# A change to a kernel

A Trainium2 kernel in raw Bass. Each change is traced through the code before it is run; then its result is given, and at the end why.

## The inputs

The reference program's inputs, by name, type and shape:

~~~text
L0_attn_x: float32 [8, 512, 128]
L0_ffn_weight: float32 [128, 128]
L1_attn_w_qkv: float32 [3072, 128]
L1_attn_w_out: float32 [128, 1024]
L1_attn_b_out: float32 [128]
L1_attn_ln_g: float32 [64]
L1_attn_ln_b: float32 [64]
L1_attn_w1: float32 [16, 64]
L1_attn_b1: float32 [16]
L1_attn_w2: float32 [1, 16]
L1_attn_b2: float32 [1]
L1_ffn_attn_norm_w: float32 [128]
L1_ffn_ffn_norm_w: float32 [128]
L1_ffn_wq: float32 [128, 128]
L1_ffn_wk: float32 [32, 128]
L1_ffn_wv: float32 [32, 128]
L1_ffn_wo: float32 [128, 128]
L1_ffn_gate_w: float32 [8, 128]
L1_ffn_expert_w: float32 [8, 128, 128]
~~~

## The kernel

This version passes the check below. Parts that the changes do not touch are left out, as marked.

~~~python
import concourse.bass as bass
from concourse import mybir
from contextlib import ExitStack
FP32 = mybir.dt.float32
BF16 = mybir.dt.bfloat16
ALU = mybir.AluOpType
ACT = mybir.ActivationFunctionType
AX = mybir.AxisListType
B, S, D = 8, 512, 128
R = 4
SEG = 64
TILES = B * R
CT = 8
CHUNKS = TILES // CT
DH, HEADS = 64, 16
PROJ = 16
TOP_K = 32
NSEL = 2 * TOP_K + 2
LOWEST = -3e38
HD4, KV4, NE = 8, 4, 8
KVD = KV4 * HD4
# ... lines 22 to 28 stand in the diff
RMS_EPS = 1e-6
LN_EPS = 1e-5
ROUND = 12582912.0
POS = 7.0
NEG = -8.0
class Phase:
    def __init__(self, nc, ctx, tag=""):
        self.nc, self.ctx, self.tag, self.all_sems = nc, ctx, tag, []
    def sb(self, name, shape, dt=FP32):
        return self.ctx.enter_context(self.nc.sbuf_tensor(self.tag + name, shape, dt))
    def ps(self, name, shape, dt=FP32):
        return self.ctx.enter_context(self.nc.psum_tensor(self.tag + name, shape, dt))
    def sem(self, name):
        self.all_sems.append(self.nc.alloc_semaphore(name=self.tag + name))
        return self.all_sems[-1]
    def close(self):
        self.nc.clear_and_free_semaphores(self.all_sems)
        self.nc.all_engine_barrier()
    def sems(self, names):
        return {n: self.sem(n) for n in names.split()}
def dilated_and_ternary_phase(nc, top, dram):
    with ExitStack() as ctx:
        ph = Phase(nc, ctx, "a_")
        sm = ph.sems(
            "loaded_first loaded zeroed ones eps ident_bf "
# ... lines 54 to 61 left out
        chunks = range(CHUNKS)
        flat = lambda a: a.rearrange("p t d -> p (t d)")
        x_in = [ph.sem(f"x_in{c}") for c in chunks]
        tiles = [slice(CT * c, CT * c + CT) for c in chunks]
        X = [top.X[:, tiles[c], :] for c in chunks]
        n = [top.N3[:, tiles[c], :] for c in chunks]
# ... lines 68 to 79 left out
        mv = {s: small(f"mv_{s}", 2) for s in st}
# ... lines 81 to 92 left out
        scale = ph.sb("scale", [128, 1])
# ... lines 94 to 98 left out
        done = [c + 1 for c in chunks]
# ... lines 100 to 106 left out
        with nc.Block() as block:
            @block.sync
            def _(sp):
                for loads, sem in ((FIRST, "loaded_first"), (OTHERS, "loaded")):
                    for name, dst in loads:
                        sp.dma_start(dst[:], dram[name]).then_inc(sm[sem], 16)
            @block.vector
            def _(dve):
                def moments(src, c, s):
                    for t in range(CT):
                        last = nc.vector.bn_stats(st[s][c][:, t, :], src(t))
                    last.then_inc(sm[s + "stats"], 1)
                    dve.wait_ge(sm[s + "stats"], done[c])
                    for t in range(CT):
                        last = nc.vector.bn_aggr(mv[s][c][:, t, :], st[s][c][:, t, :])
                    last.then_inc(sm[s + "mv"], 1)
# ... lines 123 to 149 left out
                def mean_weights():
                    dve.wait_ge(sm["loaded"], 16 * len(OTHERS))
                    nc.vector.tensor_reduce(
                        top.w_qmeanT[:, :], top.w_qkvT[:, 0:HEADS * DH].rearrange("p (h d) -> p d h", h=HEADS),
                        AX.X, ALU.add).then_inc(sm["mean_w"], 1)
# ... lines 155 to 172 left out
                def norm1(c):
                    dve.wait_ge(sm["s1_std"], done[c])
                    nc.vector.reciprocal(rs1[c][:, :], std1[c][:, :]).then_inc(sm["s1_rstd"], 1)
# ... lines 176 to 179 left out
                def sums(c):
                    dve.wait_ge(sm["s1_E"], done[c])
                    nc.vector.tensor_reduce(den[c][:, :], expS[c][:, :, :], AX.X, ALU.add).then_inc(sm["s1_sum"], 1)
# ... lines 183 to 193 left out
                def add1(c):
                    dve.wait_ge(sm["s1_ostd"], done[c])
                    nc.vector.reciprocal(ors1[c][:, :], ostd1[c][:, :]).then_inc(sm["s1_orstd"], 1)
# ... lines 197 to 312 left out
            def _(act):
# ... lines 314 to 321 left out
                def normalise1(c):
                    act.wait_ge(sm["s1_norm"], done[c])
                    for t in range(CT):
                        last = nc.scalar.activation(n[c][:, t, :], X[c][:, t, :], ACT.Identity,
                                                    bias=nb1[c][:, t:t + 1], scale=rs1[c][:, t:t + 1])
# ... lines 327 to 329 left out
                def exponential(c):
                    act.wait_ge(sm["zeroed"], done[c])
                    act.wait_ge(sm["s1_scores"], done[c])
                    for a in range(2):
                        seg = slice(SEG * a, SEG * a + SEG)
                        last = nc.scalar.activation(expS[c][seg, :, seg], PS[c][seg, :, seg], ACT.Exp,
                                                    scale=float(D) ** -0.5)
# ... lines 337 to 351 left out
                def normalise3(c):
                    act.wait_ge(sm["s3_qnorm"], done[c])
                    for t in range(CT):
                        last = nc.scalar.activation(z[c][:, t, :], PS[c][:, t, 0:DH], ACT.Identity,
                                                    bias=qnb[c][:, t:t + 1], scale=qrs[c][:, t:t + 1])
# ... lines 357 to 403 left out
            def _(pe):
# ... lines 405 to 408 left out
                def mm(out, lhsT, rhs, start=True, stop=True):
                    return nc.tensor.matmul(out, lhsT, rhs, start=start, stop=stop)
# ... lines 411 to 472 left out
                def gate(c):
                    pe.wait_ge(sm["s3_H"], done[c])
                    pe.wait_ge(sm["ones"], done[c] + 1)
                    for t in range(CT):
                        last = mm(PS[c][:, 0, PROJ * t:PROJ * t + PROJ], HT[c][:, D * t:D * t + D], top.w1T[:, :])
                    last.then_inc(sm["s3_pre"], 1)
# ... lines 479 to 487 left out
def gated_attention_phase(nc, top, dram):
    with ExitStack() as ctx:
        ph = Phase(nc, ctx, "b_")
        sm = ph.sems(
            "scores_psum scores_row top8 replaced mask_row zeroed tok_psum tok mask_bf exp_gate gate_den gate rank_psum rank_sub "
            "rank rank_rows_psum rank_rows rank_wide selT plain sel gather_psum nonsel bars gathered "
            "qk_psum qk_out qk_out_a v_psum v_out c_psum c_out yuc_psum yu_copy yu dy "
            "dots_psum diag_d diag_a dmax dmax0 centred probs em dsum den rden probs_n blocks "
            "O_psum O_out Y_psum Y")
# ... lines 497 to 504 left out
        gate = ph.sb("gate", [128, R, B])
# ... lines 506 to 521 left out
        PT = [top.O4[:, HEADS * Q:HEADS * Q + HEADS, :] for Q in range(NQ)]
# ... lines 523 to 525 left out
        HALF = HEADS // 4
        place = lambda h: h % 2 * (HEADS // 2) + h // 2
        bcast = lambda a, n: a.rearrange("p (t o) -> p t o", o=1).broadcast_to([128, a.shape[1], n])
        with nc.Block() as block:
# ... lines 530 to 654 left out
            def _(act):
                nc.scalar.activation(egate[:, :, :], top.score[:, :].rearrange("p (b r) -> p r b", r=R), ACT.Exp,
                                     scale=-1.0).then_inc(sm["exp_gate"], 1)
# ... lines 658 to 673 left out
            def _(pe):
                def mm(out, lhsT, rhs, start=True, stop=True):
                    return nc.tensor.matmul(out, lhsT, rhs, start=start, stop=stop)
# ... lines 677 to 738 left out
                for Q in range(NQ):
# ... lines 740 to 744 left out
                    for h in range(HEADS):
                        rows = slice(DH * (h % 2), DH * (h % 2) + DH)
                        at = place(h)
# ... lines 748 to 768 left out
def load_stack(sp, top, dram, b, u):
    c = b % 2
    sp.wait_ge(top.stored[b], 96)
    for a in range(2):
        at = slice(64 * a, 64 * a + SLOTS * HD4)
# ... lines 774 to 777 left out
def projection_phase(nc, top, dram):
    with ExitStack() as ctx:
        ph = Phase(nc, ctx, "c_")
        sm = ph.sems("rms_bias y_psum y_stats y_mv y_std y_rstd x y_shift shift x_stats x_mv std rstd norm a n4 aT_psum aT "
                     "q_psum k_psum v_psum q1 k1 qr kr q2 k2 q3 k3 v_ready zeroed ones")
        batches = range(B)
        two, three = range(2), range(3)
# ... lines 785 to 792 left out
        std, rs = small("std", 2, R), small("rs", 2, R)
        rms_bias = ph.sb("rms_bias", [128, 1])
        PY = [ph.ps(f"PY{c}", [128, R, D]) for c in two]
        PT = [ph.ps(f"PT{c}", [128, S]) for c in two]
        PQ = [ph.ps(f"PQ{c}", [128, S]) for c in two]
        PK = [ph.ps(f"PK{c}", [128, S]) for c in two]
        X, N4 = top.X, top.N4
        TURNS = range(-1, B + 3)
# ... lines 801 to 803 left out
        with nc.Block() as block:
# ... lines 805 to 847 left out
            def _(dve):
                def stats(src, st, mv, n, s):
# ... lines 850 to 909 left out
            def _(act):
                def normalise(n):
                    act.wait_ge(sm["norm"], n + 1)
                    wait(act, sm["aT_psum"], n - 1)
                    for t in range(R):
                        last = nc.scalar.activation(a[n % 2][:, t, :], X[:, R * n + t, :], ACT.Identity,
                                                    bias=nb[n][:, t:t + 1], scale=rs[n][:, 1, t:t + 1])
# ... lines 917 to 921 left out
                def deviations_x(n):
                    act.wait_ge(sm["x_mv"], n + 1)
                    nc.scalar.activation(std[n][:, 0, :], x_mv[n][:, :, 1], ACT.Sqrt, bias=top.eps[:, :])
                    nc.scalar.activation(std[n][:, 1, :], x_mv[n][:, :, 1], ACT.Sqrt, scale=1.0 + RMS_EPS,
                                         bias=rms_bias[:, :]).then_inc(sm["std"], 1)
# ... lines 927 to 930 left out
                def first_parts(n):
                    if n >= 3:
                        act.wait_ge(top.stored[n - 3], 96)
                    for part, ps, s0, s1 in ((Kp, PK[n % 2][0:KVD, :], "k_psum", "k1"),
                                             (Qp, PQ[n % 2][:, :], "q_psum", "q1")):
                        act.wait_ge(sm[s0], n + 1)
                        nc.scalar.activation(part[n % 3][:, 0, :], ps, ACT.Copy).then_inc(sm[s1], 1)
                def second_parts(n):
                    for part, rest, sr, s2 in ((Kp, Kr, "kr", "k2"), (Qp, Qr, "qr", "q2")):
                        act.wait_ge(sm[sr], n + 1)
                        nc.scalar.activation(part[n % 3][:, 1, :], rest[n % 2][:, :], ACT.Copy).then_inc(sm[s2], 1)
# ... lines 942 to 956 left out
            def _(pe):
                def mm(out, lhsT, rhs, start=True, stop=True):
                    return nc.tensor.matmul(out, lhsT, rhs, start=start, stop=stop)
# ... lines 960 to 970 left out
                def by_channel(n):
                    pe.wait_ge(sm["a"], n + 1)
                    wait(pe, sm["v_ready"], n - 1)
                    at = PT[n % 2][:, :].rearrange("c (p r) -> c r p", r=R)
# ... lines 975 to 977 left out
                def project(n):
                    pe.wait_ge(sm["aT"], n + 1)
                    wait(pe, sm["kr"], n - 1)
                    mm(PK[n % 2][0:KVD, :], top.wk4T[:, :], aT[n % 2][:, :]).then_inc(sm["k_psum"], 1)
                    wait(pe, sm["qr"], n - 1)
                    mm(PQ[n % 2][:, :], top.wq4T[:, :], aT[n % 2][:, :]).then_inc(sm["q_psum"], 1)
                    for t in range(R):
                        last = mm(PT[n % 2][:, KVD * t:KVD * t + KVD], aT[n % 2][:, 128 * t:128 * t + 128],
                                  top.wv4T[:, :])
                    last.then_inc(sm["v_psum"], 1)
# ... lines 988 to 996 left out
wide = lambda a, n: a.rearrange("p (t o) -> p t o", o=1).broadcast_to([128, a.shape[1], n])
by_batch = lambda a: a.rearrange("p (b n) t -> p b (n t)", b=2)
def choose(nc, dve, top, c, logits):
    sm, best, logit, index, pick = top.moe, top.best[c], top.logit[c], top.index[c], top.pick[c]
    dve.wait_ge(sm["rrms"], c + 1)
    dve.wait_ge(sm["logits"], c + 1)
    nc.vector.tensor_tensor(logit[:, :, :], logits, wide(top.rr[c][:, :], NE), ALU.mult).then_inc(sm["scale"], 1)
    dve.wait_ge(sm["scale"], c + 1)
    for t in range(CT):
        last = nc.vector.max(best[:, t, :], logit[:, t, :])
    last.then_inc(sm["best"], 1)
    dve.wait_ge(sm["best"], c + 1)
    nc.vector.tensor_tensor(top.w[c][:, 0, :], best[:, :, 1], best[:, :, 0], ALU.subtract).then_inc(sm["diff"], 1)
    for t in range(CT):
        last = nc.vector.max_index(index[:, t, :], best[:, t, :], logit[:, t, :])
    last.then_inc(sm["index"], 1)
    dve.wait_ge(sm["index"], c + 1)
    nc.vector.tensor_copy(top.indexf[c][:, :, :], index[:, :, 0:2]).then_inc(sm["picks"], 1)
    dve.wait_ge(sm["picks"], c + 1)
    for j in range(2):
        last = nc.vector.tensor_tensor(
            pick[:, j, :, :], wide(top.indexf[c][:, :, j], NE),
            top.iota[:, 0:NE].rearrange("p (o e) -> p o e", o=1).broadcast_to([128, CT, NE]), ALU.is_equal)
    last.then_inc(sm["pick1"], 1)
def weigh(nc, dve, top, c):
    sm, w, pick = top.moe, top.w[c], top.pick[c]
    dve.wait_ge(sm["ediff"], c + 1)
    nc.vector.tensor_scalar(w[:, 2, :], w[:, 1, :], 1.0, None, ALU.add).then_inc(sm["wden"], 1)
    dve.wait_ge(sm["wden"], c + 1)
    nc.vector.reciprocal(w[:, 3, :], w[:, 2, :]).then_inc(sm["w1"], 1)
    dve.wait_ge(sm["w1"], c + 1)
    nc.vector.tensor_tensor(w[:, 2, :], w[:, 3, :], top.rr[c][:, :], ALU.mult).then_inc(sm["w2"], 1)
# ... lines 1029 to 1031 left out
    nc.vector.tensor_tensor(pick[:, 0, :, :], pick[:, 0, :, :], wide(w[:, 2, :], NE), ALU.mult).then_inc(sm["comb0"], 1)
    dve.wait_ge(sm["comb0"], c + 1)
    nc.vector.tensor_tensor(pick[:, 1, :, :], pick[:, 1, :, :], wide(w[:, 3, :], NE), ALU.mult).then_inc(sm["comb0b"], 1)
    dve.wait_ge(sm["comb0b"], c + 1)
    nc.vector.tensor_tensor(top.comb[c][:, :, :], pick[:, 0, :, :], pick[:, 1, :, :], ALU.add).then_inc(sm["comb"], 1)
    dve.wait_ge(sm["comb"], c + 1)
def exp_difference(nc, act, top, c):
    act.wait_ge(top.moe["diff"], c + 1)
    nc.scalar.activation(top.w[c][:, 1, :], top.w[c][:, 0, :], ACT.Exp).then_inc(top.moe["ediff"], 1)
def tokens_by_channel(nc, top, PA, src):
    for t in range(CT):
        last = nc.tensor.transpose(PA[:, t, :], src[:, t, :], top.ident[:, :])
    return last
def project(nc, pe, top, PA, c):
    pe.wait_ge(top.moe["oT"], c + 1)
    for t in range(CT):
        lhsT = top.oT[c][:, t // R, :].rearrange("d (p r) -> d r p", r=R)[:, t % R, :]
        last = nc.tensor.matmul(PA[:, t, :], lhsT, top.wo4T[:, :], start=True, stop=True)
    last.then_inc(top.moe["proj"], 1)
def gate(nc, pe, top, logits, c):
    pe.wait_ge(top.moe["hT"], c + 1)
    for t in range(CT):
        last = nc.tensor.matmul(logits[:, NE * t:NE * t + NE], top.oT[c][:, t // 4, 128 * (t % 4):128 * (t % 4) + 128],
                                top.gate_expT[:, 0:NE], start=True, stop=True)
    last.then_inc(top.moe["logits"], 1)
def causal_attention_phase(nc, top, dram):
    with ExitStack() as ctx:
        ph = Phase(nc, ctx, "d_")
        sm = ph.sems("mask_wide S S_max part1 rest1 part2 rest2 parts mT_psum mT ST P masked PV O_sb O_T O_raw rden O_tok half_power")
        two = range(2)
        RING = 3
        SPLIT_AT = HEADS // 2 - LEAD
        ROWS_UNIT = 3 * SPLIT_AT + 2
        rows_stored = [ph.sem(f"rows_stored{c}") for c in two]
        rows_in = [ph.sem(f"rows_in{c}") for c in two]
# ... lines 1067 to 1069 left out
        m3 = [ph.sb(f"m3{c}", [128, QT, 3, HEADS], BF16) for c in two]
        mT = [ph.sb(f"mT{c}", [3 * HEADS, S], BF16) for c in two]
        P = [ph.sb(f"P{k}", [128, 2, PAIRW]) for k in range(4)]
        OT = [ph.sb(f"OT{k}", [128, S]) for k in two]
        Or = [ph.sb(f"Or{k}", [128, QT, 2, 4, HD4 + 1]) for k in two]
        rden = [ph.sb(f"rden{k}", [128, QT, 2, 4]) for k in two]
        wide_mask = ph.sb("wide_mask", [128, 512], BF16)
        masked_S = [ph.sb(f"masked_S{k}", [128, 512], BF16) for k in range(RING)]
        ring = ph.ps("pS", [128, RING, 512])
        pS = [ring[:, k, :] for k in range(RING)]
        pT = [ph.ps(f"pT{k}", [128, 2, 512]) for k in two]
        pO = ph.ps("pO", [128, S])
        pM = [pT[ROWS_UNIT % 2][0:3 * HEADS, j, S - 128:S].bitcast(BF16) for j in two]
        NS, NT, NG = 3 * HEADS, 3 * HEADS // 2, KV4
        ROWS = SLOTS * HD4
        WITH_MAX = ROWS + 3
        half = lambda a, n: slice(64 * a, 64 * a + n)
        ORDER = [8 * a + i for i in range(HEADS // 2) for a in two]
        P_AT = (0, 512, 896, 1152)
        def wait(eng, sem, value):
            if value > 0:
                eng.wait_ge(sem, value)
        def steps(step):
            for n in range(B):
                step(n, n // 2, n % 2, n < B - 1)
        def fills(pair):
            places = [2 * (pair + LEAD) + j for j in two]
            return [(1 + k // HEADS, k % HEADS, f) for f in range(3) for k in places]
        def others(n, m, c, ahead):
            return (n + 1, m + c, 1 - c) if ahead == 1 else (n + 2, m + 1, c)
        def fills_of(n, pair, unit):
            return [(ahead, k, f) for ahead, k, f in fills(pair)[2 * unit:2 * unit + 2] if n + ahead < B]
        def turn(pair, unit, at):
            g, off = divmod(3 * (pair - 2) + unit - 1 - at, 6)
            return None if off else (0 if g >= 0 else 1, g % NG)
        def turns(n, pair, unit, at):
            got = turn(pair, unit, at)
            if got is None or (got[0] == 0 and n == B) or (got[0] == 1 and n == 0):
# ... lines 1108 to 1114 stand in the diff
        O4 = [top.O4[:, CT * k:CT * k + CT, :] for k in range(EARLY)]
        CHUNK_TURNS = 11
        PE_STEPS = {1: "attention_by_channel", 4: "project", 7: "h_by_channel", 10: "gate"}
        DVE_STEPS = {2: "attention_by_channel", 5: "residual", 8: "h_by_channel", 9: "mean_square", 11: "choose", 16: "weigh"}
        ACT_STEPS, POOL_STEPS = {15: "exp_difference"}, {10: "inverse_root"}
        def early_steps(u, steps):
            return [(steps[u - CHUNK_TURNS * k], k) for k in range(EARLY) if u - CHUNK_TURNS * k in steps]
        everything = [(k + j, f) for k in range(0, HEADS, 2) for f in range(3) for j in two]
        fill_of = lambda k, f: 6 * (k // 2) + 2 * f + k % 2
        with nc.Block() as block:
            @block.sync
            def _(sp):
                def max_rows(n, m, c):
                    sp.wait_ge(sm["mT"], n + 1)
                    sp.dma_start(dram["m_store"](c), mT[c][:, :]).then_inc(rows_stored[c], 16)
                    sp.wait_ge(rows_stored[c], 16 * m + 16)
                    for a in two:
                        at = 64 * a + ROWS
                        sp.dma_start(Qs[c][at:at + 3, :, :], dram["m_load"](c, a))\
                            .then_inc(rows_in[c], 16)
                def step(n, m, c, more):
                    if more:
                        if n + 2 < B:
                            sp.wait_ge(sm["ST"], n * NT + NT // 2)
                            load_stack(sp, top, dram, n + 2, 0)
                        max_rows(n + 1, m if c == 0 else m + 1, 1 - c)
                        if n + 2 < B:
                            sp.wait_ge(sm["ST"], n * NT + NT)
                            load_stack(sp, top, dram, n + 2, 1)
# ... lines 1144 to 1146 left out
            def _(pool):
                def divide(n, g):
                    pool.wait_ge(sm["rden"], (n * NG + g) // 2 + 1)
                    k = g // 2
                    out_ = top.O4[:, QT * n:QT * n + QT, :].rearrange("p q (a x) -> p (q a) x", a=2)
# ... lines 1152 to 1171 left out
                def early_turn(u):
                    for _, k in early_steps(u, POOL_STEPS):
                        pool.wait_ge(early["ms"], k + 1)
                        nc.gpsimd.tensor_tensor(top.rr[k][:, :], top.ms[k][:, :], half_power[:, :], ALU.pow)\
                            .then_inc(early["rrms"], 1)
                nc.gpsimd.memset(half_power[:, :], -0.5).then_inc(sm["half_power"], 1)
                pool.wait_ge(sm["half_power"], 1)
# ... lines 1179 to 1185 left out
            def _(dve):
                def maxima(n, c, some):
                    for k, f in some:
# ... lines 1189 to 1191 left out
                        for q, at in ((3, 0),) if f == 0 else ((2, 0),) if f == 1 else ((1, 0), (0, 256)):
                            w = 128 * q + 128
                            last = nc.vector.tensor_tensor_reduce(
                                out=out_[:, at:at + w], in0=src[:, at:at + w], in1=wide_mask[:, 512 - w:512],
                                scale=1.0, scalar=LOWEST, op0=ALU.add, op1=ALU.max,
# ... lines 1197 to 1211 left out
                def invert(n, g):
# ... lines 1213 to 1215 left out
                    nc.vector.reciprocal(rden[k][:, :, :, :], Or[k][:, :, :, :, HD4]).then_inc(sm["rden"], 1)
# ... lines 1217 to 1230 left out
                def early_turn(u):
                    for step, k in early_steps(u, DVE_STEPS):
                        if step == "attention_by_channel":
                            dve.wait_ge(early["oT_psum"], k + 1)
                            nc.vector.tensor_copy(top.oT[k][:, :, :], by_batch(PA)).then_inc(early["oT"], 1)
                        if step == "residual":
                            dve.wait_ge(early["proj"], k + 1)
                            nc.vector.tensor_tensor(h[k], PA, h[k], ALU.add).then_inc(early["h"], 1)
                        if step == "h_by_channel":
                            dve.wait_ge(early["hT_psum"], k + 1)
                            nc.vector.tensor_copy(top.oT[k][:, :, :], by_batch(PA)).then_inc(early["hT"], 1)
                        if step == "mean_square":
                            square = top.scratch.rearrange("p n (t d) -> p (n t) d", d=D)
                            dve.wait_ge(early["h"], k + 1)
                            nc.vector.tensor_tensor(square, h[k], h[k], ALU.mult).then_inc(early["squared"], 1)
                            dve.wait_ge(early["squared"], k + 1)
                            nc.vector.tensor_reduce(top.sq[k][:, :], square, AX.X, ALU.add).then_inc(early["sq"], 1)
                            dve.wait_ge(early["sq"], k + 1)
                            nc.vector.tensor_scalar(top.ms[k][:, :], top.sq[k][:, :], 1.0 / D, RMS_EPS, ALU.mult, ALU.add)\
                                .then_inc(early["ms"], 1)
# ... lines 1251 to 1267 left out
            def _(act):
# ... lines 1269 to 1282 left out
                def evacuate(n, g):
                    act.wait_ge(sm["PV"], n * NG + g + 1)
                    wait(act, sm["O_T"], n * NG + g - 1)
                    nc.scalar.activation(OT[g % 2][:, :], pO[:, :], ACT.Copy).then_inc(sm["O_sb"], 1)
                def step(n, m, c, more):
                    for pair in range(HEADS // 2):
                        for unit in range(3):
# ... lines 1290 to 1295 left out
                            nc.scalar.activation(P[pair % 4][:, :, P_AT[unit]:P_AT[unit] + w],
                                                 pT[(3 * pair + unit) % 2][:, :, 0:w], ACT.Exp,
                                                 scale=float(HD4) ** -0.5).then_inc(sm["P"], 1)
# ... lines 1299 to 1316 left out
            def _(pe):
                def mm(out, lhsT, rhs, start=True, stop=True):
                    return nc.tensor.matmul(out, lhsT, rhs, start=start, stop=stop)
                def first(n, m, c, some):
                    for k, f in some:
# ... lines 1322 to 1324 left out
                        wait(pe, sm["S_max"], n * NS + fill - RING + 1)
# ... lines 1326 to 1385 left out
                def early_turn(u):
                    for step, k in early_steps(u, PE_STEPS):
                        if step == "attention_by_channel":
                            pe.wait_ge(sm["S_max"], B * NS)
                            pe.wait_ge(sm["O_tok"], 2 * (NG // 2) * (k + 1))
                            wait(pe, early["hT"], k)
                            tokens_by_channel(nc, top, PA, O4[k]).then_inc(early["oT_psum"], 1)
                        if step == "project":
                            project(nc, pe, top, PA, k)
                        if step == "h_by_channel":
                            pe.wait_ge(early["h"], k + 1)
                            tokens_by_channel(nc, top, PA, h[k]).then_inc(early["hT_psum"], 1)
                        if step == "gate":
                            wait(pe, early["scale"], k)
                            gate(nc, pe, top, logits, k)
                first(0, 0, 0, everything)
                rows(0, 0)
                first(1, 0, 1, everything[:6 * LEAD])
                steps(step)
                for pair, unit in LAST_TURNS:
                    outputs(B, B // 2, 0, pair, unit)
                    early_turn(3 * HEADS // 2 + 3 * pair + unit)
        ph.close()
# ... lines 1409 to 1415 stand in the diff
        small = lambda name, *shape, dt=FP32: [ph.sb(f"{name}{c}", [128, *shape], dt) for c in chunks]
        oT = top.oT
        hT = oT
        moe = small("moe", CT, D)
        rs, std = (small(name, CT) for name in ("rs", "std"))
        comb = top.comb
# ... lines 1422 to 1495 stand in the diff
                        .then_inc(sm["shift"], 1)
# ... lines 1497 to 1502 stand in the diff
                    if LAG <= u < TILES + LAG:
                        sum_tile(u - LAG)
                    for step, c in due(u, DVE_STEPS):
# ... lines 1506 to 1543 stand in the diff
                for u in TURNS:
                    if 0 <= u < TILES and u % 2:
                        act.wait_ge(early["comb"], u // CT + 1)
                        act.wait_ge(sm["exp_psum"], u + 1)
# ... lines 1548 to 1554 stand in the diff
                        if step == "attention_by_channel":
                            attention_by_channel(c)
                        if step == "h_by_channel":
                            h_by_channel(c)
                        if step == "mean_square":
# ... lines 1560 to 1567 stand in the diff
            def _(pe):
# ... lines 1569 to 1596 stand in the diff
        top = Phase(nc, ctx)
        top.X = top.sb("X", [128, TILES, D])
        top.N3 = top.sb("N3", [128, TILES, D])
        top.N4 = top.N3
        top.V4 = top.sb("V4", [128, TILES, KV4, VW])
        top.shift = top.sb("shift", [128, TILES])
        top.O4 = top.sb("O4", [128, TILES, D])
        top.Qs = [top.sb(f"Qs{c}", [128, HEADS // 2, S], BF16) for c in range(2)]
# ... lines 1605 to 1610 stand in the diff
        small = lambda name, *shape, dt=FP32: [top.sb(f"{name}{c}", [128, CT, *shape], dt) for c in range(CHUNKS)]
        top.sq, top.ms, top.rr = (small(name) for name in ("sq", "ms", "rr"))
        top.best, top.logit, top.index = small("best", 8), small("logit", NE), small("index", 8, dt=mybir.dt.uint32)
        top.indexf, top.comb = small("indexf", 2), small("comb", NE)
        top.pick = [top.sb(f"pick{c}", [128, 2, CT, NE]) for c in range(CHUNKS)]
        top.w = [top.sb(f"weights{c}", [128, 4, CT]) for c in range(CHUNKS)]
        top.stacks = [[top.sem(f"stacks{c}{u}") for u in range(2)] for c in range(2)]
        top.ident = top.sb("ident", [128, 128])
        top.ident_bf = top.sb("ident_bf", [128, 128], BF16)
        top.eps = top.sb("eps", [128, 1])
        top.eps_rms = top.sb("eps_rms", [128, 1])
        top.hadamard = top.sb("hadamard", [128, D])
        top.centre = top.sb("centre", [128, D])
        top.ternT = top.sb("ternT", [128, 3, D], BF16)
        top.w_qmeanT = top.sb("w_qmeanT", [128, DH])
        top.ln_gb = top.sb("ln_gb", [DH, 2])
        top.w1T = top.sb("w1T", [DH + 1, PROJ])
        top.w2 = top.sb("w2", [128, PROJ])
        top.b2 = top.sb("b2", [128, 1])
        top.score = top.sb("score", [128, TILES])
        top.w_qkvT = top.sb("w_qkvT", [128, 3 * HEADS * DH])
        top.w_outT = top.sb("w_outT", [128, HEADS // 2, D])
        top.b_out = top.sb("b_out", [B, D])
        top.iota = top.sb("iota", [128, TOP_K + 1])
        top.iota_col = top.sb("iota_col", [128, 1])
        top.batch_rows = top.sb("batch_rows", [B, 2, 128])
        top.batch_rows_bf = top.sb("batch_rows_bf", [B, 2, 128], BF16)
        top.first_row = top.sb("first_row", [128, 128])
        top.lower_f = top.sb("lower_f", [128, 128])
        top.lower = top.sb("lower", [128, 128], BF16)
        top.ones_bf = top.sb("ones_bf", [128, 128], BF16)
        spare = top.w_qkvT[:, :].rearrange("p (k n t) -> p k n t", k=3, n=2)
        top.oT = [spare[:, 0, :, :], spare[:, 1, :, :], spare[:, 2, :, :],
                  top.w_outT[:, :, :].rearrange("p (n a) d -> p n (a d)", n=2)]
        top.scratch = top.oT[2]
        top.selT = [top.sb(f"selT{Q}", [128, S]) for Q in range(2)]
        top.Y = [top.sb(f"Y{Q}", [128, D]) for Q in range(2)]
        top.yU = [top.sb(f"yU{Q}", [128, D]) for Q in range(2)]
        top.qkv4T = top.sb("qkv4T", [128, D + 2 * KVD])
        top.wq4T, top.wk4T, top.wv4T = (top.qkv4T[:, 0:D], top.qkv4T[:, D:D + KVD], top.qkv4T[:, D + KVD:D + 2 * KVD])
        top.wo4T = top.sb("wo4T", [128, D])
        top.gate_expT = top.sb("gate_expT", [128, NE + NE * D])
        top.norm_w = top.sb("norm_w", [128, 2])
        top.mask_f = top.sb("mask_f", [128, 128])
        top.mask_bf = top.sb("mask_bf", [128, 128], BF16)
# ... lines 1656 to 1715 left out
~~~

## The check

Each version is built for the chip and then run in the instruction-level simulator with its race detector on. The run must end, and the outputs must be finite and agree with the reference within bounds. A version can fail by a data race, a semaphore race, a deadlock, NaN or inf, wrong values, a read of memory that it has not written, or a refusal by the build. The simulator fills memory that was never written with NaN and refuses most reads of bytes that still belong to an earlier tile.

## Change 1, to the kernel above

~~~diff
--- before.py
+++ after.py
@@ -22,7 +22,7 @@
 VW = 32
 QT = S // 128
 SLOTS = 6
-EARLY = 2
+EARLY = 1
 PAIRS = ((0, 3, 0, 0), (3, 2, 0, 1), (5, 1, 0, 2))
 PAIRW = 512 + 384 + 256 + 128
 LEAD = 3
@@ -1108,7 +1108,7 @@
                 return []
             return [(n - got[0], got[1], got[0])]
         LAST_TURNS = [(u // 3, u % 3) for u in range(9)]
-        early, half_power = top.moe, ph.sb("half_power", [128, CT])
+        early, half_power = top.moe, top.half_power
         PA = ring[:, 0:2, :].rearrange("p a (t d) -> p (a t) d", d=D)
         logits = ring[:, 2, 0:CT * NE]
         h = [top.N4[:, CT * k:CT * k + CT, :] for k in range(EARLY)]
@@ -1409,7 +1409,7 @@
 def experts_phase(nc, top, dram, out):
     with ExitStack() as ctx:
         ph = Phase(nc, ctx, "e_")
-        sm = ph.sems("sq rms exp_psum scaled_d scaled_a halved summed total stats mv std rstd shift norm y out stored")
+        sm = ph.sems("sq exp_psum scaled_d scaled_a halved summed total stats mv var rstd shift norm y y_last out out_last stored")
         early = top.moe
         chunks = range(CHUNKS)
         two = range(2)
@@ -1422,74 +1422,99 @@
         st, mv = small("st", CT, 6), small("mv", CT, 2)
         T = [ph.sb(f"T{k}", [128, NE, D]) for k in range(2)]
         T += [top.Qs[k][:, 0:4, :].bitcast(FP32).rearrange("p a (b d) -> p (a b) d", d=D) for k in two]
-        PA = [ph.ps(f"PA{k}", [128, CT, D]) for k in two]
-        PE_ = [ph.ps(f"PE{k}", [128, NE, D]) for k in two]
+        PA = ph.ps("PA", [128, CT, D])
+        RING = 3
+        PE_ = [ph.ps(f"PE{k}", [128, NE, D]) for k in range(RING)]
+        LAST = CHUNKS - 1
+        HALF = CT // 2
+        scaled = lambda u: (sm["scaled_a" if u % 2 else "scaled_d"], u // 2 + 1)
         X = [top.X[:, CT * c:CT * c + CT, :] for c in chunks]
         h = [top.N4[:, CT * c:CT * c + CT, :] for c in chunks]
         O4 = [top.O4[:, CT * c:CT * c + CT, :] for c in chunks]
         LAG = 2
-        PE_STEPS = {-11: "attention_by_channel", -9: "project", -7: "h_by_channel", -5: "gate"}
-        DVE_STEPS = {-8: "residual", -4: "choose", -2: "weigh", 11: "total", 13: "normalise"}
-        ACT_STEPS = {-10: "attention_by_channel", -7: "mean_square", -6: "h_by_channel", -3: "exp_difference",
-                     12: "deviation", 13: "normalise"}
-        TURNS = range(TILES + 6)
+        PE_STEPS = {-8: "attention_by_channel", -7: "project", -5: "h_by_channel", -4: "gate"}
+        DVE_STEPS = {-6: "residual", -3: "choose", -1: "weigh", 6: "total_first", 10: "total", 12: "normalise"}
+        ACT_STEPS = {-8: "attention_by_channel", -6: "mean_square", -5: "h_by_channel", -2: "exp_difference",
+                     12: "normalise"}
+        POOL_STEPS = {-5: "inverse_root", 11: "deviation"}
+        TURNS = range(TILES + 5)
         def due(u, steps):
             return [(steps[u - CT * c], c) for c in chunks if u - CT * c in steps and (c >= EARLY or u >= CT * c)]
         with nc.Block() as block:
             @block.sync
             def _(sp):
-                for c in chunks:
+                for c in chunks[:LAST]:
                     sp.wait_ge(sm["out"], c + 1)
                     sp.dma_start(out[:, CT * c:CT * c + CT, :], moe[c][:, :, :]).then_inc(sm["stored"], 16)
-                sp.wait_ge(sm["stored"], 16 * CHUNKS)
+                for n, half in enumerate((slice(HALF, CT), slice(0, HALF))):
+                    sp.wait_ge(sm["out_last"], n + 1)
+                    at = slice(CT * LAST + half.start, CT * LAST + half.stop)
+                    sp.dma_start(out[:, at, :], moe[LAST][:, half, :]).then_inc(sm["stored"], 16)
+                sp.wait_ge(sm["stored"], 16 * (LAST + 2))
             @block.gpsimd
             def _(pool):
                 def finish(c):
                     pool.wait_ge(sm["y"], c + 1)
                     nc.gpsimd.tensor_tensor(moe[c][:, :, :], h[c][:, :, :], X[c][:, :, :], ALU.add)\
                         .then_inc(sm["out"], 1)
-                for u in range(TILES):
-                    pool.wait_ge(sm["scaled_a" if u % 2 else "scaled_d"], u // 2 + 1)
-                    nc.gpsimd.tensor_tensor(T[u % 4][:, 0:NE // 2, :], T[u % 4][:, 0:NE // 2, :],
-                                            T[u % 4][:, NE // 2:NE, :], ALU.add).then_inc(sm["halved"], 1)
-                    if u > CT and u % CT == 7:
-                        finish(u // CT - 1)
-                finish(CHUNKS - 1)
+                def inverse_root(c):
+                    pool.wait_ge(sm["sq"], c - EARLY + 1)
+                    nc.gpsimd.tensor_scalar(top.ms[c][:, :], top.sq[c][:, :], 1.0 / D, RMS_EPS, ALU.mult, ALU.add)\
+                        .then_inc(early["ms"], 1)
+                    pool.wait_ge(early["ms"], c + 1)
+                    nc.gpsimd.tensor_tensor(top.rr[c][:, :], top.ms[c][:, :], top.half_power[:, :], ALU.pow)\
+                        .then_inc(early["rrms"], 1)
+                def deviation(c):
+                    pool.wait_ge(sm["mv"], c + 2 if c == LAST else c + 1)
+                    nc.gpsimd.tensor_scalar(std[c][:, :], mv[c][:, :, 1], 1.0, LN_EPS, ALU.mult, ALU.add)\
+                        .then_inc(sm["var"], 1)
+                    pool.wait_ge(sm["var"], c + 1)
+                    nc.gpsimd.tensor_tensor(rs[c][:, :], std[c][:, :], top.half_power[:, :], ALU.pow)\
+                        .then_inc(sm["rstd"], 1)
+                for u in TURNS:
+                    if 1 <= u <= TILES:
+                        sem, count = scaled(u - 1)
+                        pool.wait_ge(sem, count)
+                        product = T[(u - 1) % 4]
+                        nc.gpsimd.tensor_tensor(product[:, 0:NE // 2, :], product[:, 0:NE // 2, :],
+                                                product[:, NE // 2:NE, :], ALU.add).then_inc(sm["halved"], 1)
+                    for step, c in due(u, POOL_STEPS):
+                        if step == "inverse_root":
+                            inverse_root(c)
+                        if step == "deviation":
+                            deviation(c)
+                    if u > CT and u % CT == 6 and u // CT - 2 in chunks:
+                        finish(u // CT - 2)
             @block.vector
             def _(dve):
                 def residual(c):
                     dve.wait_ge(early["proj"], c + 1)
-                    nc.vector.tensor_tensor(h[c][:, :, :], PA[c % 2][:, :, :], h[c][:, :, :], ALU.add)\
+                    nc.vector.tensor_tensor(h[c][:, :, :], PA[:, :, :], h[c][:, :, :], ALU.add)\
                         .then_inc(early["h"], 1)
-                def inverse_root(c):
-                    dve.wait_ge(sm["rms"], c - 1)
-                    nc.vector.reciprocal(top.rr[c][:, :], top.ms[c][:, :]).then_inc(top.moe["rrms"], 1)
                 def scale_tile(u):
                     dve.wait_ge(sm["exp_psum"], u + 1)
                     if u >= 4:
                         dve.wait_ge(sm["summed"], u - 3)
-                    nc.vector.tensor_tensor(T[u % 4][:, :, :], PE_[0][:, :, :], wide(comb[u // CT][:, u % CT, :], D),
+                    nc.vector.tensor_tensor(T[u % 4][:, :, :], PE_[u % RING][:, :, :], wide(comb[u // CT][:, u % CT, :], D),
                                             ALU.mult).then_inc(sm["scaled_d"], 1)
                 def sum_tile(u):
                     dve.wait_ge(sm["halved"], u + 1)
                     nc.vector.tensor_reduce(moe[u // CT][:, u % CT, :],
                                             T[u % 4][:, 0:NE // 2, :].rearrange("p e d -> p d e"),
                                             AX.X, ALU.add).then_inc(sm["summed"], 1)
-                def total(c):
-                    dve.wait_ge(sm["summed"], c * CT + CT)
-                    nc.vector.tensor_tensor(h[c][:, :, :], h[c][:, :, :], moe[c][:, :, :], ALU.add)\
+                def total(c, at, done):
+                    dve.wait_ge(sm["summed"], CT * c + at.stop)
+                    nc.vector.tensor_tensor(h[c][:, at, :], h[c][:, at, :], moe[c][:, at, :], ALU.add)\
                         .then_inc(sm["total"], 1)
-                    dve.wait_ge(sm["total"], c + 1)
-                    for t in range(CT):
+                    dve.wait_ge(sm["total"], done)
+                    for t in range(at.start, at.stop):
                         last = nc.vector.bn_stats(st[c][:, t, :], h[c][:, t, :])
                     last.then_inc(sm["stats"], 1)
-                    dve.wait_ge(sm["stats"], c + 1)
-                    for t in range(CT):
+                    dve.wait_ge(sm["stats"], done)
+                    for t in range(at.start, at.stop):
                         last = nc.vector.bn_aggr(mv[c][:, t, :], st[c][:, t, :])
                     last.then_inc(sm["mv"], 1)
                 def normalise(c):
-                    dve.wait_ge(sm["std"], c + 1)
-                    nc.vector.reciprocal(rs[c][:, :], std[c][:, :]).then_inc(sm["rstd"], 1)
                     dve.wait_ge(sm["rstd"], c + 1)
                     nc.vector.scalar_tensor_tensor(out=std[c][:, :], in0=mv[c][:, :, 0], scalar=-1.0,
                                                    in1=rs[c][:, :], op0=ALU.mult, op1=ALU.mult)\
@@ -1497,6 +1522,19 @@
                     dve.wait_ge(sm["shift"], c + 1)
                     nc.vector.tensor_tensor(std[c][:, :], std[c][:, :], top.shift[:, CT * c:CT * c + CT], ALU.add)\
                         .then_inc(sm["norm"], 1)
+                def finish_last():
+                    c = LAST
+                    dve.wait_ge(sm["norm"], c + 1)
+                    for t in range(HALF, CT):
+                        last = nc.vector.tensor_scalar(h[c][:, t, :], h[c][:, t, :], rs[c][:, t:t + 1], std[c][:, t:t + 1],
+                                                       ALU.mult, ALU.add)
+                    last.then_inc(sm["y_last"], 1)
+                    dve.wait_ge(sm["y_last"], 1)
+                    nc.vector.tensor_tensor(moe[c][:, HALF:CT, :], h[c][:, HALF:CT, :], X[c][:, HALF:CT, :], ALU.add)\
+                        .then_inc(sm["out_last"], 1)
+                    dve.wait_ge(sm["y"], c + 1)
+                    nc.vector.tensor_tensor(moe[c][:, 0:HALF, :], h[c][:, 0:HALF, :], X[c][:, 0:HALF, :], ALU.add)\
+                        .then_inc(sm["out_last"], 1)
                 for u in TURNS:
                     if 0 <= u < TILES and u % 2 == 0:
                         scale_tile(u)
@@ -1506,38 +1544,34 @@
                         if step == "residual":
                             residual(c)
                         if step == "choose":
-                            inverse_root(c)
-                            choose(nc, dve, top, c, PA[c % 2][:, 0, 0:CT * NE].rearrange("p (t e) -> p t e", e=NE))
+                            choose(nc, dve, top, c, PA[:, 0, 0:CT * NE].rearrange("p (t e) -> p t e", e=NE))
                         if step == "weigh":
                             weigh(nc, dve, top, c)
+                        if step == "total_first" and c == LAST:
+                            total(c, slice(0, HALF), c + 1)
                         if step == "total":
-                            total(c)
+                            total(c, slice(HALF if c == LAST else 0, CT), c + 2 if c == LAST else c + 1)
                         if step == "normalise":
                             normalise(c)
+                            if c == LAST:
+                                finish_last()
             @block.scalar
             def _(act):
                 def attention_by_channel(c):
                     act.wait_ge(early["oT_psum"], c + 1)
-                    nc.scalar.activation(oT[c][:, :, :], by_batch(PA[c % 2][:, :, :]), ACT.Copy).then_inc(early["oT"], 1)
+                    nc.scalar.activation(oT[c][:, :, :], by_batch(PA[:, :, :]), ACT.Copy).then_inc(early["oT"], 1)
                 def h_by_channel(c):
                     act.wait_ge(early["hT_psum"], c + 1)
-                    nc.scalar.activation(hT[c][:, :, :], by_batch(PA[c % 2][:, :, :]), ACT.Copy).then_inc(early["hT"], 1)
+                    nc.scalar.activation(hT[c][:, :, :], by_batch(PA[:, :, :]), ACT.Copy).then_inc(early["hT"], 1)
                 def mean_square(c):
                     act.wait_ge(early["h"], c + 1)
                     for t in range(CT):
                         last = nc.scalar.activation(moe[c][:, t, :], h[c][:, t, :], ACT.Square,
                                                     accum_out=top.sq[c][:, t:t + 1])
                     last.then_inc(sm["sq"], 1)
-                    act.wait_ge(sm["sq"], c - EARLY + 1)
-                    nc.scalar.activation(top.ms[c][:, :], top.sq[c][:, :], ACT.Sqrt, scale=1.0 / D, bias=top.eps_rms[:, :])\
-                        .then_inc(sm["rms"], 1)
-                def deviation(c):
-                    act.wait_ge(sm["mv"], c + 1)
-                    nc.scalar.activation(std[c][:, :], mv[c][:, :, 1], ACT.Sqrt, bias=top.eps[:, :])\
-                        .then_inc(sm["std"], 1)
                 def normalise(c):
                     act.wait_ge(sm["norm"], c + 1)
-                    for t in range(CT):
+                    for t in range(HALF if c == LAST else CT):
                         last = nc.scalar.activation(h[c][:, t, :], h[c][:, t, :], ACT.Identity,
                                                     bias=std[c][:, t:t + 1], scale=rs[c][:, t:t + 1])
                     last.then_inc(sm["y"], 1)
@@ -1548,7 +1582,7 @@
                         if u >= 4:
                             act.wait_ge(sm["summed"], u - 3)
                         for e in range(NE):
-                            last = nc.scalar.activation(T[u % 4][:, e, :], PE_[1][:, e, :], ACT.Copy,
+                            last = nc.scalar.activation(T[u % 4][:, e, :], PE_[u % RING][:, e, :], ACT.Copy,
                                                         scale=comb[u // CT][:, u % CT, e:e + 1])
                         last.then_inc(sm["scaled_a"], 1)
                     for step, c in due(u, ACT_STEPS):
@@ -1560,8 +1594,6 @@
                             mean_square(c)
                         if step == "exp_difference":
                             exp_difference(nc, act, top, c)
-                        if step == "deviation":
-                            deviation(c)
                         if step == "normalise":
                             normalise(c)
             @block.tensor
@@ -1569,28 +1601,29 @@
                 def mm(out_, lhsT, rhs, start=True, stop=True):
                     return nc.tensor.matmul(out_, lhsT, rhs, start=start, stop=stop)
                 def attention_by_channel(c):
-                    tokens_by_channel(nc, top, PA[c % 2], O4[c]).then_inc(early["oT_psum"], 1)
+                    pe.wait_ge(early["scale"], c)
+                    tokens_by_channel(nc, top, PA, O4[c]).then_inc(early["oT_psum"], 1)
                 def h_by_channel(c):
                     pe.wait_ge(early["h"], c + 1)
-                    tokens_by_channel(nc, top, PA[c % 2], h[c]).then_inc(early["hT_psum"], 1)
+                    tokens_by_channel(nc, top, PA, h[c]).then_inc(early["hT_psum"], 1)
                 tokens = lambda c, t: hT[c][:, t // 4, 128 * (t % 4):128 * (t % 4) + 128]
                 for u in TURNS:
                     if 0 <= u < TILES:
-                        if u >= 2:
-                            pe.wait_ge(sm["scaled_a" if u % 2 else "scaled_d"], u // 2)
+                        if u >= RING:
+                            pe.wait_ge(*scaled(u - RING))
                         for a in two:
-                            last = mm(PE_[u % 2][:, 4 * a:4 * a + 4, :], tokens(u // CT, u % CT),
+                            last = mm(PE_[u % RING][:, 4 * a:4 * a + 4, :], tokens(u // CT, u % CT),
                                       top.gate_expT[:, NE + 512 * a:NE + 512 * a + 512])
                         last.then_inc(sm["exp_psum"], 1)
                     for step, c in due(u, PE_STEPS):
                         if step == "attention_by_channel":
                             attention_by_channel(c)
                         if step == "project":
-                            project(nc, pe, top, PA[c % 2], c)
+                            project(nc, pe, top, PA, c)
                         if step == "h_by_channel":
                             h_by_channel(c)
                         if step == "gate":
-                            gate(nc, pe, top, PA[c % 2][:, 0, :], c)
+                            gate(nc, pe, top, PA[:, 0, :], c)
         ph.close()
 def sandwich(nc, dram, out):
     with ExitStack() as ctx:
@@ -1605,6 +1638,7 @@
         top.Ks = [top.sb(f"Ks{c}", [128, KV4 // 2, S], BF16) for c in range(2)]
         top.Qp = [top.sb(f"Qp{c}", [128, 3, S], BF16) for c in range(3)]
         top.Kp = [top.sb(f"Kp{c}", [KVD, 3, S], BF16) for c in range(3)]
+        top.half_power = top.sb("half_power", [128, CT])
         top.stored = [top.sem(f"stored{n}") for n in range(B)]
         top.moe = top.sems("oT_psum oT proj h squared sq ms rrms hT_psum hT logits scale best diff index picks pick1 ediff wden "
                            "w1 w2 comb0 comb0b comb")
~~~

### Trace

1. Hunks in the diff's order.
   - `EARLY = 1`: chunks finished early in the attention phase.
   - `half_power` becomes `top.half_power`, [128, 8] fp32.
   - Semaphore list: `rms`, `std` go; `var`, `y_last`, `out_last` come.
   - PSUM: one `PA`, three `PE_`. New `LAST`, `HALF`, `scaled`, step tables, `TURNS = range(TILES + 5)`.
   - SP: three whole stores, then two half stores.
   - Pool: halving shifted one turn, `inverse_root`, `deviation`, `finish` moved.
   - DVE: `total` in halves, reciprocals gone, `finish_last`.
   - ACT: two Sqrt steps gone, half-length last `normalise`, `PE_[u % RING]`.
   - PE: a `scale` wait before `attention_by_channel`, ring waits.
   - Top: `half_power` allocated.

2. PSUM space. `PA` is 8·128·4 = 4096 bytes, 2 banks. Three `PE_` take 6 banks. The sum is 8 banks, 16384 bytes, exactly the partition. Each 512-column matmul covers one bank. The fit is exact and legal. SBUF grows by 32 bytes per partition for `half_power`, less what the d_ phase gives back.

3. Who writes `top.half_power` before phase e_? The d_ phase still issues `nc.gpsimd.memset(half_power[:, :], -0.5)` and waits `half_power` at 1 on Pool. The name now points to the top buffer, so it outlives the phase, and `ph.close()` puts an all-engine barrier between. Pool reads it with `ALU.pow` in SBUF, as the early step does. The values are present.

4. Do the early counts agree? With `EARLY` at 1 the d_ phase leaves `ms`, `rrms`, `scale`, `comb` each at 1. In e_, chunk 1: `inverse_root(1)` waits phase `sq` at 1-1+1 = 1, met by `mean_square(1)`, the first increment. It raises `ms` to 2 and waits for 2; `rrms` then becomes 2, which `choose` awaits as c+1. Chunk 3 gives `sq` 3, `ms` 4. `due` starts chunk 1 at u = 8-8 = 0, so none of its steps falls before the range. These counts hold.

5. Can a single `PA` be overwritten while still read? `attention_by_channel(1)` on PE waits `scale` at 1, already reached; chunk 2 waits 2, the completion of `choose(1)`'s read of the logits. `project` waits `oT`, which follows ACT's copy out of `PA`. `h_by_channel` waits `h`, which follows DVE's residual read. `gate` waits `hT`. Each reuse of the two banks has its wait.

6. Ring of `PE_`. Turn 3 waits `scaled(0)` = `scaled_d` 1; turn 4 waits `scaled_a` 1; turn 31 waits `scaled(28)` = `scaled_d` 15. Tile 28 is the fifteenth even tile, so 15 is right. Readers use `u % RING` on both engines. The bank pairs are different for tiles in flight, and a reused pair has been read.

7. Halving. Pool at turn 1 waits `scaled(0)` and halves T[0]; DVE at turn 2 does `sum_tile(0)` after `halved` 1. At turn 32 Pool halves tile 31, and DVE sums it at turn 33. A T slot is rewritten at u only after `summed` u-3, that is after tile u-4 was summed. No cycle arises: turn 2's residual needs `project` from PE turn 1, and Pool's turn 3 root needs ACT's turn 2.

8. Does ACT's Square scratch in `moe[c]` meet the DVE sums? `moe[1]` is written at turn 2, its sums begin at turn 10. DVE has by then waited on `rrms` in `choose`, which follows Pool's wait on `sq`. Ordered.

9. `total` for the last chunk. `total_first` at 24+6 = 30 waits `summed` 24+4 = 28, supplied by tile 27 at turn 29. It brings `total`, `stats`, `mv` to 4 after chunks 0 to 2 made 3. `total` at turn 34 waits `summed` 32 and brings them to 5. `deviation(3)` at turn 35 waits `mv` at 5. `normalise(3)` falls at turn 36, the last turn of `range(37)`. `var`, `rstd`, `norm` reach 4 in turn. The chain through the last chunk completes.

10. `finish_last`: ACT handles tiles 0-3 of chunk 3 and raises `y` to 4; DVE handles 4-7, waits `y_last` 1, then writes `moe` 4:8 and 0:4 with `out_last` 1 and 2. SP's slices are taken in the same order, upper half first. Those two stores pair with the increments.

11. Whole stores. SP runs `for c in chunks[:LAST]`, c = 0, 1, 2, waiting `out` at 1, 2, 3. The only increment of `out` is in `finish`. Its only call is
   `if u > CT and u % CT == 6 and u // CT - 2 in chunks: finish(u // CT - 2)`.
   With TILES = 8·4 = 32 and CT = 8, `TURNS` is 0..36. Turns with remainder 6 above 8:
   - u = 14: 1-2 = -1, not in chunks.
   - u = 22: chunk 0.
   - u = 30: chunk 1.
   - u = 38: chunk 2, but the loop ends at 36.
   
   The removed code had a `finish(CHUNKS - 1)` after its loop; the new Pool block has nothing after it.

12. Could something else supply the third `out`? `finish_last` raises `out_last`, a different semaphore, and serves chunk 3. The Pool block stands whole in the diff. So `out` stops at 2, chunk 2's `moe` is never finished, and SP stands at `sp.wait_ge(sm["out"], 3)`. The two half stores queued behind it are never issued.

13. Does anything fail earlier? Steps 2 to 10 found no race, space fault or unwritten read, and `finish(0)`, `finish(1)` wait `y` 1 and 2, raised at turns 12 and 20. The missing call is fixed by loop arithmetic and occurs on every schedule. The other engines should run to the all-engine barrier while SP never arrives. The forecast is a hang on `out` reaching 3.

Verdict before the run: it deadlocks (chance of passing: 3 in 100).

### Result

The version deadlocked.

~~~text
DeadlockException: Deadlock detected!
simulate(): machine quiescent with 5 timeline(s) still parked — deadlock:
  Core 0: SP is stuck at I-7891 (DMACopy, kernel.py:1448): e_out (Sem151) is 2 and must be >= 3. Everything found on this core that adds to it has run; PL I-7986 (TensorTensor, kernel.py:1458) is the last in program order.
  Core 0: DVE is stuck at I-8814 (EventSemaphore, just after kernel.py:1536): barrier_Pool_Activation_PE_DVE_SP_release (Sem97) is 0 and must be >= 1. PL I-8819 (EventSemaphore, just before kernel.py:45) would add 4, but comes 1 instruction after I-8818, where PL is stuck; 1 more instruction would add to it.
  Core 0: PE is stuck at I-8812 (EventSemaphore, just after kernel.py:1602): barrier_Pool_Activation_PE_DVE_SP_release (Sem97) is 0 and must be >= 1. PL I-8819 (EventSemaphore, just before kernel.py:45) would add 4, but comes 1 instruction after I-8818, where PL is stuck; 1 more instruction would add to it.
  Core 0: PL is stuck at I-8818 (EventSemaphore, just before kernel.py:45): barrier_Pool_Activation_PE_DVE_SP_gather (Sem96) is 3 and must be >= 4. SP I-8815 (Drain, just after kernel.py:1452) would add 1, but comes 4 instructions after I-7891, where SP is stuck; 4 more instructions would add to it.
  Core 0: ACT is stuck at I-8810 (EventSemaphore, just after kernel.py:1575): barrier_Pool_Activation_PE_DVE_SP_release (Sem97) is 0 and must be >= 1. PL I-8819 (EventSemaphore, just before kernel.py:45) would add 4, but comes 1 instruction after I-8818, where PL is stuck; 1 more instruction would add to it.
~~~

## Trying a fix

Steps 11 and 12 found this fault. The message's `e_out` at 2, needed at 3, is SP waiting for chunk 2; the PL TensorTensor it names is the last `finish`. The four barrier waits follow from SP. A third call must fall inside `TURNS`: remainder 4 gives turns 20, 28 and 36.

~~~diff
--- before.py
+++ after.py
@@ -1484,5 +1484,5 @@
                         if step == "deviation":
                             deviation(c)
-                    if u > CT and u % CT == 6 and u // CT - 2 in chunks:
+                    if u > CT and u % CT == 4 and u // CT - 2 in chunks:
                         finish(u // CT - 2)
             @block.vector
~~~

Turn 12 gives chunk -1 and is skipped; turns 20, 28 and 36 finish chunks 0, 1 and 2, so `out` reaches 3. Their `y` counts come from ACT turns 12, 20 and 28, so no wait closes a cycle, and `deviation(3)` at turn 35 still precedes the last call. No space or other count changes. The remaining risk is a fault in the half stores or chunk 2's store, which the hang kept from running. Chance of passing: 93 in 100.

The patched version passed the check.

The run confirms for the simulator that three `finish` calls free SP, and that chunk 2's store and both half stores complete; the patched version was not run on a chip. The patch cures the fault. It finishes chunk 2 only in the last turn, and both half stores are queued behind that chunk's store. "A third call must fall inside `TURNS`" is too strong: a `finish(2)` after the loop would also supply it.

## Why change 1 failed

The rule comes from the code and the message: a wait whose increments all together lie below its value never passes. Before the change, `u % CT == 7` with `finish(u // CT - 1)` fired at turns 15, 23 and 31 for chunks 0, 1 and 2, and the call after the loop served chunk 3. A chip would hang too; the Trainium skill's page on debugging hangs names an unsatisfiable semaphore wait as a cause.

The trace in hindsight. The forecast of the hang was right. Steps 11 and 12 decided it, and both hold. Step 4's counts of `scale` and `comb` at 1 rested partly on left-out lines, since the DVE early calls of `choose` and `weigh` are not printed. The patched version's pass settles for the simulator the doubts closed in steps 2 to 10: the eight-bank fit, the reuse of `PA`, the `PE_` ring and the split last chunk, all of which it keeps. The trace named no second fault, and the run showed none.

To carry over. When a software-pipelined loop changes its offsets or loses a trailing call, list every turn at which the guarded call fires, up to the last turn of the range, add any calls outside the loop, and compare the number of increments with the highest value the consumer waits for.
